# A change to a kernel

A Trainium2 kernel in raw Bass for eight cores. Each change is traced through the code before it is run; then its result is given, and at the end why.

## The inputs

From the reference program:

~~~python
kernel_name = 'mk_adaln_d2_jaxref_r8_90e687'
~~~

The reference program's inputs, by name, type and shape, before any split over the cores:

~~~text
L0_attn_X: float32 [16, 512, 128]
L0_attn_W_q: float32 [128, 256]
L0_attn_W_k: float32 [128, 256]
L0_attn_W_v: float32 [128, 256]
L0_attn_W_o: float32 [256, 128]
L0_attn_lambda_q1: float32 [8, 16]
L0_attn_lambda_k1: float32 [8, 16]
L0_attn_lambda_q2: float32 [8, 16]
L0_attn_lambda_k2: float32 [8, 16]
L0_attn_rms_scale: float32 [32]
L0_ffn_m1: float32 [128, 64]
L0_ffn_m2: float32 [64, 8, 64]
L0_ffn_mb: float32 [8, 64]
L0_ffn_w1: float32 [128, 8, 64]
L0_ffn_w2: float32 [64, 8, 128]
L0_ffn_b2: float32 [128]
L0_c: float32 [16, 128]
L0_wmod: float32 [128, 768]
L1_attn_W_qkv: float32 [128, 3072]
L1_attn_W_out: float32 [1024, 128]
L1_ffn_wqkv: float32 [2, 128, 1536]
L1_ffn_q_scale: float32 [2, 64]
L1_ffn_k_scale: float32 [2, 64]
L1_ffn_wo: float32 [2, 512, 128]
L1_ffn_ln_g: float32 [2, 128]
L1_ffn_ln_b: float32 [2, 128]
L1_ffn_w1: float32 [2, 128, 682]
L1_ffn_b1: float32 [2, 682]
L1_ffn_w2: float32 [2, 341, 128]
L1_ffn_b2: float32 [2, 128]
L1_c: float32 [16, 128]
L1_wmod: float32 [128, 768]
~~~

## The kernel

This version passes the check below. Parts that the changes do not touch are left out, as marked.

~~~python
from contextlib import ExitStack
import numpy as np
import concourse.bass as bass
from concourse import mybir
from concourse.alu_op_type import AluOpType as ALU
ACT = mybir.ActivationFunctionType
AX = mybir.AxisListType
F32 = mybir.dt.float32
BF16 = mybir.dt.bfloat16
I32 = mybir.dt.int32
CORES = 8
P = 128
B_ALL, N, D = 16, 512, 128
B = B_ALL // CORES
NT = N // P
EPS = 1e-5
NEG = -1e30
H0, DH0 = 8, 16
LAMBDA_INIT = 0.8
FB, FX, FL = 8, 64, 64
H1, DH1 = 16, 64
DEPTH, HW, DHW, WIN = 2, 8, 64, 64
INNER = HW * DHW
HID = int(D * 4 * 2 / 3)
QK_SCALE = 8.0
NEWTON = 3
RSQRT = 1 + 3 * NEWTON
GUESS = float(0x5F3759DF)
CH = [min(P, HID - c * P) for c in range(-(-HID // P))]
NC = len(CH)
HEADS = 8
EXTRA = 65
PROB_SLOTS, TURN_SLOTS, BLANK_SLOTS = 4, 4, 4
TURN_LAG_QK = {False: 3, True: 6}
NORM_LAG = 5
TURN_LAG, MIX_LAG, END_LAG = 2, 4, 5
PAIR_LAG = 2
BEHIND = 65.0
ATT_BASE, ATT_COL = 0.3, 1.5 / 512
def host_tables():
# ... lines 41 to 47 left out
    half = np.arange(0, DHW, 2, dtype=f)
# ... lines 49 to 53 left out
    halves = lambda c, s_: (np.concatenate([c, c], 1).astype(f), np.concatenate([s_, -s_], 1).astype(f))
# ... lines 55 to 65 left out
    halves2 = np.tile(np.concatenate([tri, tri2, low, high], 1), (2, 1))
# ... lines 67 to 75 left out
class Signal:
    def __init__(self, ctx, nc, name, *per):
        self.sem, self.per = ctx.enter_context(nc.semaphore(name)), per
    def at(self, n, r=0):
        assert 1 <= n <= self.per[r], (n, r, self.per)
        return sum(self.per[:r]) + n
class Shape:
    def __init__(self, parts, local, out):
        self.parts, self.local, self.out = parts, local, out
        self.chains = HEADS * parts
        self.cells = []
        self.order = [1, 2, 3, 0] if local else list(range(NT))
        for qt in self.order:
            n = self.keys(qt)[1]
            m = min(4, N // n)
            self.cells += [(qt, c, m) for c in range(0, self.chains, m)]
        self.pairs = [(qt, p) for qt in self.order for p in range(self.chains // 2)]
        self.group = 4 * parts
        self.groups = NT * HEADS // 4
    def keys(self, qt):
        if self.local:
            return (0, P) if qt == 0 else (P * qt - WIN, P + WIN)
        return 0, P * (qt + 1)
    def tile(self, c):
        return c // 8 if self.parts == 2 else c // 2
    def blocks(self, i):
        qt, c0, m = self.cells[i]
        if self.local and qt:
            return [(c0 + u, 2 * P * u + P * e, qt - 1 + e) for u in range(m) for e in range(2)]
        n = self.keys(qt)[1]
        return [(c0 + u, n * u + P * kt, kt) for u in range(m) for kt in range(qt + 1)]
    def probs_at(self, i, u):
        qt = self.cells[i][0]
        n = self.keys(qt)[1]
        at = 2 * P * u + WIN if self.local and qt else n * u
        return slice(at, at + n)
    def pair(self, i, u):
        qt, c0, _ = self.cells[i]
        return self.pairs.index((qt, (c0 + u) // 2))
    def last_cell(self, pair):
        return max(i for i, (_, _, m) in enumerate(self.cells) for u in range(m) if self.pair(i, u) == pair)
    def group_of(self, i):
        qt, c0, _ = self.cells[i]
        return self.order.index(qt) * 2 + c0 // self.group
    def first(self, i):
        return self.cells[i][1] % self.group == 0
    def last(self, i):
        return (self.cells[i][1] + self.cells[i][2]) % self.group == 0
class Pairs:
    def __init__(self, pairs):
        self.pairs = pairs
        self.kinds = [[(3, 0)], [(2, 0), (0, 3 * P)], [(1, 0)]]
        self.cells = [(p, kind) for p in range(pairs) for kind in range(3)]
    def items(self, i):
        return [(qt, at, P * (qt + 1)) for qt, at in self.kinds[self.cells[i][1]]]
    def blocks(self, i):
        return [(qt, at + P * kt, kt) for qt, at, _ in self.items(i) for kt in range(qt + 1)]
    def last(self, i):
        return self.cells[i][1] == 2
FULL0 = Shape(2, False, 2 * DH0)
PAIR1 = Pairs(HEADS // 2)
LOCAL = Shape(1, True, DHW)
ROUNDS = [FULL0, PAIR1, PAIR1, LOCAL, LOCAL]
def attention_steps(A, weight=1.0):
    steps = [("att", ATT_BASE + ATT_COL * A.cells[i][2] * A.keys(A.cells[i][0])[1]) for i in range(len(A.cells))] + [("att", 0.8)] * END_LAG
    return [(name, weight * w) for name, w in steps]
def pair_steps(A):
    return [("att", 2.6)] * len(A.cells) + [("att", 0.8)] * PAIR_LAG
def proj_steps(local):
    return max(12, 8 + TURN_LAG_QK[local])
def stream_steps():
    steps = [("mod", 2)] * 4 + [("norm", 7), ("turn", 2.72), ("proj", 9.504), ("proj", 7.92)] + attention_steps(FULL0)
# ... lines 148 to 158 left out
STEPS = stream_steps()
def plan():
    ends = []
    for s in range(B):
        at = BEHIND * s
        for name, w in STEPS:
            ends.append((at + w / 2, s, name))
            at += w
    return [(s, name) for _, s, name in sorted(ends, key=lambda e: e[0])]
PLAN = plan()
def weave(streams):
    for s, name in PLAN:
        got = next(streams[s])
        assert got == name, (got, name)
def adaln_kernel(nc, a, out):
    with ExitStack() as ctx:
        def sb(name, shape, dt=F32):
            return ctx.enter_context(nc.sbuf_tensor(name, shape, dt))
        def signal(name, *per):
            return Signal(ctx, nc, name, *(per or (1,)))
        ps = ctx.enter_context(nc.psum_tensor("ps", [P, 8, N], F32))
        ident, identb, shift = sb("ident", [P, P]), sb("identb", [P, P], BF16), sb("shift", [P, 2 * P])
# ... lines 181 to 204 left out
        turns = sb("turns", [P, DEPTH, 4, NT, DHW])
        wqkv, wow = sb("wqkv", [P, DEPTH, 3 * INNER]), sb("wow", [P, DEPTH, 4, D])
        gw1, gw2 = sb("gw1", [P, DEPTH, 2 * HID]), sb("gw2", [P, DEPTH, NC, D])
        class Stream:
            def __init__(self, s):
# ... lines 210 to 219 left out
                self.turn = sb(n("turn"), [P, TURN_SLOTS, N])
                self.probs = sb(n("probs"), [P, PROB_SLOTS, N])
                self.o = sb(n("o"), [P, NT, N])
                self.rr = sb(n("rr"), [P, 2, 8])
                self.sums = sb(n("sums"), [P, HEADS // 2, NT, 2])
                self.st, self.mv = sb(n("st"), [P, NT, 2, 6]), sb(n("mv"), [P, NT, 2])
# ... lines 226 to 229 left out
                self.rot = [(self.o if u < NT else self.probs)[:, u % NT, :] for u in range(2 * NT)]
                self.sq = self.blank[:, :, :, :].rearrange("p (s c) e n -> p s (c e n)", s=2)
                self.spread = self.blank[:, 0:2, :, :].rearrange("p s e n -> p (s e n)")
                self.parts = self.hT[:, :].rearrange("p (u d) -> p u d", u=2)
                self.oT = self.q
                self.lrT = self.k[0:FL + 1, 0, :]
                self.eq, self.mask, self.hid0 = (self.probs[:, i, :] for i in range(3))
                self.aT = self.q
                self.gel, self.hid = self.q[:, 0:NC, :], self.k[:, 0:NC, :]
                pairs = [0 if A is PAIR1 else len(A.pairs) for A in ROUNDS]
                cells = [len(A.cells) for A in ROUNDS]
                banks = [len(A.cells) * (2 if A is PAIR1 else 1) for A in ROUNDS]
                self.x_loaded = signal(n("x_loaded"), 16)
                self.stored = signal(n("stored"), 16)
                self.stat = signal(n("stat"), 4, 4, 4, 4, 8, 8)
                self.aggr = signal(n("aggr"), *[4] * 6)
                self.var_eps = signal(n("var_eps"), *[1] * 6)
                self.rstd_done = signal(n("rstd_done"), *[1] * 6)
                self.xhat = signal(n("xhat"), 4, 4, 4, 4, 8, 8)
                self.turned = signal(n("turned"), 1, 1, 1, 0, 1, 1)
                self.h_ready = signal(n("h_ready"), 1, 1, 1, 0, 1, 1)
                self.proj = signal(n("proj"), 6, 12, 12, 12, 12)
                self.v_ready = signal(n("v_ready"), 2, 4, 4, 4, 4)
                self.q0_ready = signal(n("q0_ready"), 2)
                self.k0_ready = signal(n("k0_ready"), 2)
                self.prod = signal(n("prod"), 0, 16, 16, 16, 16)
                self.rotated = signal(n("rotated"), 0, 16, 16, 16, 16)
                self.turned_qk = signal(n("turned_qk"), 0, 8, 8, 8, 8)
                self.qk_ready = signal(n("qk_ready"), 0, 8, 8, 8, 8)
                self.v_ones = signal(n("v_ones"), 1, 1)
                self.squared = signal(n("squared"), 8, 8)
                self.ss = signal(n("ss"), 8, 8)
                self.ss_kept = signal(n("ss_kept"), *[1] * 4)
                self.rn_step = signal(n("rn_step"), *[RSQRT] * 4)
                self.normed = signal(n("normed"), 8, 8)
                self.blanked = signal(n("blanked"), *pairs)
                self.scores = signal(n("scores"), *banks)
                self.maxed = signal(n("maxed"), *banks)
                self.exped = signal(n("exped"), *banks)
                self.turned_p = signal(n("turned_p"), *banks)
                self.copied = signal(n("copied"), *cells)
                self.mixed = signal(n("mixed"), *cells)
                self.inverse = signal(n("inverse"), *[A.pairs if A is PAIR1 else A.groups * A.parts for A in ROUNDS])
                self.spread_done = signal(n("spread_done"), *[A.pairs if A is PAIR1 else 0 for A in ROUNDS])
                self.copied1 = signal(n("copied1"), *[len(A.cells) if A is PAIR1 else 0 for A in ROUNDS])
                self.o_ready = signal(n("o_ready"), *[A.pairs if A is PAIR1 else A.groups for A in ROUNDS])
                self.o_joined = signal(n("o_joined"), FULL0.groups)
                self.edged = signal(n("edged"), 1, 1)
                self.o_squared = signal(n("o_squared"))
                self.o_ss = signal(n("o_ss"))
                self.o_ms = signal(n("o_ms"))
                self.rms_step = signal(n("rms_step"), RSQRT)
                self.o_scaled = signal(n("o_scaled"))
                self.o_turned = signal(n("o_turned"), 2, 0, 0, 4, 4)
                self.oT_act = signal(n("oT_act"), 1, 0, 0, 2, 2)
                self.oT_dve = signal(n("oT_dve"), 1, 0, 0, 2, 2)
                self.out = signal(n("out"), *[1] * 5)
# ... lines 287 to 310 left out
            def bank(self, n):
                return ps[:, self.base + n, :]
            def tiles(self, n):
                return self.bank(n).rearrange("p (t d) -> p t d", t=NT)
# ... lines 315 to 331 left out
        loaded = {part: ctx.enter_context(nc.semaphore("loaded_" + part)) for part in loads}
        s_const, s_silu, s_modc, s_mod, s_gate, s_lam, s_masks, s_wo0, s_turns = (ctx.enter_context(nc.semaphore("s_" + w)) for w in (
            "const", "silu", "modc", "mod", "gate", "lam", "masks", "wo0", "turns"))
        CONSTS = 6 + 2 * B
        GATED = 3 + 4
        block = ctx.enter_context(nc.Block())
        def wait_loaded(eng, part):
            eng.wait_ge(loaded[part], 16 * len(loads[part]))
        def issue(eng, part):
            for dst, src in loads[part]:
                eng.dma_start(dst, src).then_inc(loaded[part], 16)
        @block.sync
        def _(sp):
# ... lines 345 to 356 left out
        def pe_norm_turn(pe, st, n, xhats, bank):
            pe.wait_ge(st.xhat.sem, st.xhat.at(xhats, n))
            for t in range(NT):
                ins = pe.transpose(st.bank(bank)[:, t * P:(t + 1) * P], st.tmp[:, t, :], ident[:, :])
            ins.then_inc(st.turned.sem, 1)
        def pe_scores(pe, st, A, r, i):
# ... lines 363 to 365 left out
            if i >= 2:
                pe.wait_ge(st.exped.sem, st.exped.at(i - 1, r))
            pe.wait_ge(st.blanked.sem, st.blanked.at(A.pair(i, m - 1) + 1, r))
            mask = band[:, P + WIN - n:] if A.local else causal
            w = mask.shape[1]
            for u in range(m):
                pe.matmul(bank[:, u * n:(u + 1) * n], st.blank[:, A.pair(i, u) % BLANK_SLOTS, (c0 + u) % 2, :], st.k[:, A.tile(c0 + u), k0:k0 + n], start=True, stop=False)
                ins = pe.matmul(bank[:, (u + 1) * n - w:(u + 1) * n], identb[:, :], mask, start=False, stop=True)
            ins.then_inc(st.scores.sem, 1)
        def pe_turn(pe, st, A, r, i):
            pe.wait_ge(st.exped.sem, st.exped.at(i + 1, r))
            if i >= 1:
                pe.wait_ge(st.copied.sem, st.copied.at(i, r))
            for b, (_, at, _) in enumerate(A.blocks(i)):
                ins = pe.transpose(st.bank(2)[:, b * P:(b + 1) * P], st.probs[:, i % PROB_SLOTS, at:at + P], ident[:, :])
            ins.then_inc(st.turned_p.sem, 1)
        def pe_mix(pe, st, A, r, i, v):
            w = A.out + 1
            if i == 0:
                pe.wait_ge(st.v_ones.sem, st.v_ones.at(1, min(r, 1)))
            pe.wait_ge(st.copied.sem, st.copied.at(i + 1, r))
            if A.first(i) and i:
                pe.wait_ge(st.o_ready.sem, st.o_ready.at(A.group_of(i), r))
            blocks = A.blocks(i)
            for b, (c, _, kt) in enumerate(blocks):
# ... lines 391 to 394 left out
        def pe_attention(pe, st, A, r, v):
            for i in range(len(A.cells) + END_LAG):
                if i < len(A.cells):
                    pe_scores(pe, st, A, r, i)
                if 0 <= i - MIX_LAG < len(A.cells):
                    pe_mix(pe, st, A, r, i - MIX_LAG, v)
                if 0 <= i - TURN_LAG < len(A.cells):
                    pe_turn(pe, st, A, r, i - TURN_LAG)
                yield "att"
        def pe_pair_scores(pe, st, A, r, k):
            pair, first = A.cells[k][0], 2 * k
            if k >= 2:
                pe.wait_ge(st.copied1.sem, st.copied1.at(k - 1, r))
            if k >= 1:
                pe.wait_ge(st.copied.sem, st.copied.at(k, r))
            for qt, at, n in A.items(k):
                for e in range(2):
                    half = slice(64 * e, 64 * e + 64)
                    pe.matmul(st.bank((first + e) % 3)[:, at:at + n], st.q[half, pair, qt * P:(qt + 1) * P], st.k[half, pair, 0:n], start=True, stop=False)
                for h in range(2):
                    for e in range(2):
                        half, to = slice(64 * e, 64 * e + 64), at + n - P + WIN * h
                        ins = pe.matmul(st.bank((first + e) % 3)[:, to:to + WIN], picks[h][half, :], steps[h][half, :], start=False, stop=(h == 1))
                        if h and qt == A.items(k)[-1][0]:
                            ins.then_inc(st.scores.sem, 1)
        def pe_pair_turn(pe, st, A, r, k):
            for e in range(2):
                pe.wait_ge(st.exped.sem, st.exped.at(2 * k + e + 1, r))
                for _, at, _ in A.blocks(k):
                    to = at + 2 * P * e if A.last(k) else at
                    ins = pe.transpose(st.bank((2 * k + (0 if A.last(k) else e)) % 3)[:, to:to + P], st.probs[:, 2 * (k % 2) + e, at:at + P], ident[:, :])
                if e or not A.last(k):
                    ins.then_inc(st.turned_p.sem, 1)
        def pe_pair_spread(pe, st, A, r, k):
            pe.wait_ge(st.spread_done.sem, st.spread_done.at(A.cells[k][0] + 1, r))
            for qt in range(NT):
                ins = pe.transpose(st.bank((2 * k + 1) % 3)[:, qt * P:(qt + 1) * P], st.spread[:, qt * P:(qt + 1) * P], ident[:, :])
            ins.then_inc(st.turned_p.sem, 1)
        def pe_pair_mix(pe, st, A, r, k):
            pair = A.cells[k][0]
            pe.wait_ge(st.copied.sem, st.copied.at(k + 1, r))
            if not A.last(k):
                pe.wait_ge(st.copied1.sem, st.copied1.at(k + 1, r))
            if pair and k % 3 == 0:
                pe.wait_ge(st.o_ready.sem, st.o_ready.at(pair, r))
            for qt, at, kt in A.blocks(k):
                for e in range(2):
                    part = st.turn[:, 2 * (k % 2), at + 2 * P * e:at + 2 * P * e + P] if A.last(k) else st.turn[:, 2 * (k % 2) + e, at:at + P]
                    ins = pe.matmul(st.bank(3)[64 * e:64 * e + 64, qt * P:(qt + 1) * P], st.v1[:, kt, 2 * pair + e, 0:DH1], part, start=(kt == 0), stop=(kt == qt))
            ins.then_inc(st.mixed.sem, 1)
        def pe_pair_attention(pe, st, A, r):
            pe.wait_ge(st.qk_ready.sem, st.qk_ready.at(8, r))
            pe.wait_ge(st.v_ready.sem, st.v_ready.at(4, r))
            for k in range(len(A.cells) + PAIR_LAG):
                if k >= 2 and A.last(k - 2):
                    pe_pair_spread(pe, st, A, r, k - 2)
                if 0 <= k - 1 < len(A.cells):
                    pe_pair_turn(pe, st, A, r, k - 1)
                if k >= PAIR_LAG:
                    pe_pair_mix(pe, st, A, r, k - PAIR_LAG)
                if k < len(A.cells):
                    pe_pair_scores(pe, st, A, r, k)
                yield "att"
        def pe_pair_out(pe, st, A, r, wo):
            pe.wait_ge(st.o_ready.sem, st.o_ready.at(A.pairs, r))
            for qt in range(NT):
                for f in range(A.pairs):
                    ins = pe.matmul(st.bank(0)[:, qt * P:(qt + 1) * P], st.oT[:, f, qt * P:(qt + 1) * P], wo[:, f, :], start=(f == 0), stop=(f == A.pairs - 1))
            ins.then_inc(st.out.sem, 1)
            yield "out"
        def pe_flip_out(pe, st, A, r, wo):
# ... lines 466 to 470 left out
            yield "flip"
            pe.wait_ge(st.oT_act.sem, st.oT_act.at(blocks // 2, r))
            pe.wait_ge(st.oT_dve.sem, st.oT_dve.at(blocks // 2, r))
            for qt in range(NT):
                for f in range(blocks):
# ... lines 476 to 499 left out
        def pe_mod_rows(pe):
            for b in range(B):
                for n, (l, seg) in enumerate(((0, 2), (0, 5), (1, 2), (1, 5), (1, 3), (1, 4))):
                    to = ps[:, 5 + b, n * D:(n + 1) * D] if n < 4 else ps[:, 7, (2 * b + n - 4) * D:(2 * b + n - 3) * D]
                    ins = pe.matmul(to, cT[:, l, b:b + 1].to_broadcast([P, P]), wmod[l][:, seg * D:(seg + 1) * D], start=True, stop=True)
            ins.then_inc(s_mod, 1)
        def pe_stream(pe, st):
# ... lines 507 to 584 left out
            for l in range(DEPTH):
# ... lines 586 to 600 left out
                yield from pe_attention(pe, st, LOCAL, r, st.v1)
                pe.wait_ge(st.o_ready.sem, st.o_ready.at(LOCAL.groups, r))
                yield from pe_flip_out(pe, st, LOCAL, r, wow[:, l])
                pe.wait_ge(st.y_att.sem, st.y_att.at(1, l))
# ... lines 605 to 629 left out
        def _(pe):
            wait_loaded(pe, "first")
            pe.wait_ge(s_silu, 4)
            for l in range(2):
                for n, seg in enumerate((0, 1, 3, 4)):
                    ins = pe.matmul(ps[:, 4, (4 * l + n) * B:(4 * l + n + 1) * B], wmod[l][:, seg * D:(seg + 1) * D], cT[:, l, :], start=True, stop=True)
            ins.then_inc(s_modc, 1)
            pe.wait_ge(s_const, CONSTS)
            weave([pe_stream(pe, st) for st in streams])
        def act_norm_end(act, st, n, bank, scale, bias):
            act.wait_ge(st.turned.sem, st.turned.at(1, n))
            act.activation(st.hT[:, :], st.bank(bank), ACT.Identity, bias=bias, scale=scale).then_inc(st.h_ready.sem, 1)
        def act_attention(act, st, A, r):
            for i in range(len(A.cells) + END_LAG):
                t = i - TURN_LAG
                if 0 <= t < len(A.cells):
                    act.wait_ge(st.turned_p.sem, st.turned_p.at(t + 1, r))
                    if t >= TURN_SLOTS:
                        act.wait_ge(st.mixed.sem, st.mixed.at(t - TURN_SLOTS + 1, r))
                    n = P * len(A.blocks(t))
                    act.copy(st.turn[:, t % TURN_SLOTS, 0:n], st.bank(2)[:, 0:n]).then_inc(st.copied.sem, 1)
                if i < len(A.cells):
                    qt, c0, m = A.cells[i]
                    n = A.keys(qt)[1]
                    act.wait_ge(st.maxed.sem, st.maxed.at(i + 1, r))
                    if i >= PROB_SLOTS:
                        act.wait_ge(st.turned_p.sem, st.turned_p.at(i - PROB_SLOTS + 1, r))
                    if A.local and i == 0:
                        act.wait_ge(st.edged.sem, st.edged.at(1, r - 3))
                    for u in range(m):
                        col = A.chains * qt + c0 + u
                        ins = act.activation(st.probs[:, i % PROB_SLOTS, A.probs_at(i, u)], st.bank(i % 2)[:, u * n:(u + 1) * n], ACT.Exp, bias=st.nm[:, col:col + 1])
                    ins.then_inc(st.exped.sem, 1)
                yield "att"
        def act_pair_attention(act, st, A, r):
            for k in range(len(A.cells) + PAIR_LAG):
                t = k - 1
                if 0 <= t < len(A.cells):
                    pair = A.cells[t][0]
                    if t >= 2:
                        act.wait_ge(st.turned_p.sem, st.turned_p.at(2 * t - (3 if A.last(t - 2) else 2), r))
                    for e in range(2):
                        act.wait_ge(st.maxed.sem, st.maxed.at(2 * t + e + 1, r))
                        for qt, at, n in A.items(t):
                            col = 2 * (NT * pair + qt) + e
                            ins = act.activation(st.probs[:, 2 * (t % 2) + e, at:at + n], st.bank((2 * t + e) % 3)[:, at:at + n], ACT.Exp,
                                                 bias=st.nm[:, col:col + 1], accum_out=st.sums[:, pair, qt, e:e + 1])
                        ins.then_inc(st.exped.sem, 1)
                    act.wait_ge(st.turned_p.sem, st.turned_p.at(2 * t + 1, r))
                    if t >= 2:
                        act.wait_ge(st.mixed.sem, st.mixed.at(t - 1, r))
                    act.copy(st.turn[:, 2 * (t % 2), :], st.bank(2 * t % 3)).then_inc(st.copied.sem, 1)
                yield "att"
        def act_flip(act, st, A, r):
            for f in range(0, HEADS * A.out // P, 2):
                act.wait_ge(st.o_turned.sem, st.o_turned.at(f + 1, r))
                act.copy(st.oT[:, f, :], st.bank(f)).then_inc(st.oT_act.sem, 1)
            yield "flip"
            yield "out"
        def act_project(act, st, r, local):
            for n in range(proj_steps(local)):
                if local and n < 8:
                    act.wait_ge(st.proj.sem, st.proj.at(n + 1, r))
                    if n >= 2:
                        act.wait_ge(st.ss.sem, st.ss.at(n - 1, r - 3))
                    act.activation(st.sq[:, n % 2, :], st.bank(n % 3), ACT.Square).then_inc(st.squared.sem, 1)
                if 8 <= n < 12:
                    act.wait_ge(st.proj.sem, st.proj.at(n + 1, r))
                    act.copy(st.v1[:, n - 8, :, 0:DH1], st.bank(n % 3).rearrange("p (h d) -> p h d", d=DH1)).then_inc(st.v_ready.sem, 1)
                u = n - TURN_LAG_QK[local]
                if 0 <= u < 8:
                    act.wait_ge(st.turned_qk.sem, st.turned_qk.at(u + 1, r))
                    act.copy((st.k if u < NT else st.q)[:, :, u % NT * P:(u % NT + 1) * P], st.bank(3).rearrange("p (f n) -> p f n", n=P)).then_inc(st.qk_ready.sem, 1)
                yield "proj"
        def act_stream(act, st):
# ... lines 705 to 721 left out
            act.wait_ge(st.o_joined.sem, st.o_joined.at(FULL0.groups))
            act.activation(st.probs[:, 0:2, :].rearrange("p s (t n) -> p (s t) n", n=256), st.o[:, :, 0:256], ACT.Square).then_inc(st.o_squared.sem, 1)
            yield "rms"
            yield "scale"
# ... lines 726 to 729 left out
            act.wait_ge(st.f_low.sem, st.f_low.at(1))
            act.copy(st.lrT[0:FL, :], st.bank(0)[0:FL, :]).then_inc(st.f_lowc.sem, 1)
            act.copy(st.lrT[FL:FL + 1, :], one[FL:FL + 1, :].to_broadcast([1, N])).then_inc(st.f_lowc.sem, 1)
            yield "low"
            for t in range(NT):
# ... lines 735 to 737 left out
                act.wait_ge(st.f_turned.sem, st.f_turned.at(t + 1))
                act.copy(st.aT[:, :, t * P:(t + 1) * P], st.bank(2).rearrange("p (j n) -> p j n", j=4)).then_inc(st.f_aT.sem, 1)
                yield "lift"
            yield "ffn"
# ... lines 742 to 751 left out
            for l in range(DEPTH):
                r = 3 + l
                act.wait_ge(st.y_turned.sem, st.y_turned.at(1, l))
                act.copy(st.hT[0:64, :], st.bank(2)[0:64, :]).then_inc(st.y_shift.sem, 1)
                act.copy(st.hT[64:128, 1:N], st.bank(2)[64:128, 0:N - 1]).then_inc(st.y_shift.sem, 1)
                act.copy(st.hT[64:128, 0:1], zero[64:128, :]).then_inc(st.y_shift.sem, 1)
                yield "shift"
                yield from act_project(act, st, r, True)
# ... lines 760 to 772 left out
        def _(act):
            wait_loaded(act, "first")
            act.activation(cE[:, :, :], cT[:, :, :], ACT.Exp, scale=-1.0).then_inc(s_silu, 1)
            act.wait_ge(s_lam, 3)
            act.activation(lamd[:, :, :], lamd[:, :, :], ACT.Exp).then_inc(s_lam, 1)
            act.wait_ge(s_const, CONSTS)
            weave([act_stream(act, st) for st in streams])
        def pool_rstd(pool, st, n):
            pool.wait_ge(st.aggr.sem, st.aggr.at(4, n))
            pool.tensor_tensor(st.var[:, :], st.mv[:, :, 1], epsc[:, :].to_broadcast([P, NT]), ALU.add).then_inc(st.var_eps.sem, 1)
            pool.wait_ge(st.var_eps.sem, st.var_eps.at(1, n))
            pool.tensor_tensor(st.rstd[:, :], st.var[:, :], mhalf[:, :].to_broadcast([P, NT]), ALU.pow).then_inc(st.rstd_done.sem, 1)
        def pool_attention(pool, st, A, r):
            def blank(p):
                qt, pair = A.pairs[p]
                if p >= BLANK_SLOTS:
                    pool.wait_ge(st.scores.sem, st.scores.at(A.last_cell(p - BLANK_SLOTS) + 1, r))
                if r:
                    pool.wait_ge(st.qk_ready.sem, st.qk_ready.at(NT + qt + 1, r))
                keep = parts8[:, 2 * (pair % 4):2 * (pair % 4) + 2] if A.parts == 2 else heads2
                pool.tensor_tensor(st.blank[:, p % BLANK_SLOTS, :, :], st.q[:, A.tile(2 * pair), qt * P:(qt + 1) * P].unsqueeze(1).to_broadcast([P, 2, P]),
                                   keep.unsqueeze(2).to_broadcast([P, 2, P]), ALU.mult).then_inc(st.blanked.sem, 1)
            done = 0
            for i in range(len(A.cells) + END_LAG):
# ... lines 797 to 799 left out
                if A.local and i == 0:
                    pool.wait_ge(st.turned_qk.sem, st.turned_qk.at(8, r))
                    pool.memset(st.probs[:, :, :].rearrange("p s (u n) -> p s u n", u=2)[:, :, :, 0:WIN], 0.0).then_inc(st.edged.sem, 1)
                g = i - END_LAG
                if A.parts == 2 and g >= 0 and A.last(g):
                    qt, g = A.cells[g][0], A.group_of(g)
                    pool.wait_ge(st.o_ready.sem, st.o_ready.at(g + 1, r))
                    both = st.parts[:, g % 2, :].rearrange("p (h s d) -> p h s d", s=2, d=A.out)
                    to = st.o[:, qt, g % 2 * P:(g % 2 + 1) * P].rearrange("p (h d) -> p h d", d=A.out)
                    pool.tensor_tensor(to, both[:, :, 0], both[:, :, 1], ALU.add).then_inc(st.o_joined.sem, 1)
                yield "att"
        def pool_pair_attention(pool, st, A, r):
            for k in range(len(A.cells) + PAIR_LAG):
                if 0 <= k - 1 < len(A.cells) and A.last(k - 1):
                    pair = A.cells[k - 1][0]
                    if pair:
                        pool.wait_ge(st.turned_p.sem, st.turned_p.at(2 * (k - 3), r))
                    pool.wait_ge(st.inverse.sem, st.inverse.at(pair + 1, r))
                    pool.tensor_copy(st.spread.rearrange("p (w d) -> p w d", d=DH1), st.sums[:, pair, :, :].rearrange("p t e -> p (t e)").unsqueeze(2).to_broadcast([P, 2 * NT, DH1])).then_inc(st.spread_done.sem, 1)
                yield "att"
        def pool_project(pool, st, r, local):
            for n in range(proj_steps(local)):
                if n < 8:
                    pool.wait_ge(st.prod.sem, st.prod.at(2 * n + 2, r))
                    pairs = lambda w, e: w.rearrange("p (h two i) -> p h two i", two=2, i=DHW // 2)[:, :, e, :] if local else w.rearrange("p (n two) -> p n two", two=2)[:, :, e]
                    for e in range(2):
                        pool.tensor_tensor(pairs(st.rot[n], e), pairs(st.prods[n % 2][:, 0, :], e), pairs(st.prods[n % 2][:, 1, :], 1 - e), ALU.add).then_inc(st.rotated.sem, 1)
                yield "proj"
        def pool_stream(pool, st):
# ... lines 829 to 892 left out
        def dve_stats(dve, st, n, src, moved=None):
            for t in range(NT):
                if moved is None:
                    dve.bn_stats(st.st[:, t, 0, :], src[:, t, :]).then_inc(st.stat.sem, 1)
                else:
                    dve.bn_stats(st.st[:, t, 0, :], src[:, t, 0:64]).then_inc(st.stat.sem, 1)
                    dve.bn_stats(st.st[:, t, 1, :], moved[:, t, :]).then_inc(st.stat.sem, 1)
            dve.wait_ge(st.stat.sem, st.stat.at(4 if moved is None else 8, n))
            dve.tensor_copy(idle[:, 0:1], mhalf[:, 0:1])
            for t in range(NT):
                dve.bn_aggr(st.mv[:, t, :], st.st[:, t, 0, :] if moved is None else st.st[:, t, :, :]).then_inc(st.aggr.sem, 1)
        def dve_xhat(dve, st, n, src, moved=None):
            dve.wait_ge(st.rstd_done.sem, st.rstd_done.at(1, n))
            halves = ((slice(0, D), src),) if moved is None else ((slice(0, 64), src[:, :, 0:64]), (slice(64, D), moved))
            for t in range(NT):
                for part, w in halves:
                    dve.tensor_scalar(st.tmp[:, t, part], w[:, t, :], st.mv[:, t, 0:1], st.rstd[:, t:t + 1], ALU.subtract, ALU.mult).then_inc(st.xhat.sem, 1)
        def dve_rsqrt(dve, step, r, x, y, t):
            dve.tensor_scalar(y.bitcast(I32), x.bitcast(I32), -0.5, GUESS, ALU.mult, ALU.add).then_inc(step.sem, 1)
            for n in range(NEWTON):
                dve.wait_ge(step.sem, step.at(3 * n + 1, r))
                dve.scalar_tensor_tensor(t, x, -0.5, y, ALU.mult, ALU.mult).then_inc(step.sem, 1)
                dve.wait_ge(step.sem, step.at(3 * n + 2, r))
                dve.tensor_tensor(t, t, y, ALU.mult).then_inc(step.sem, 1)
                dve.wait_ge(step.sem, step.at(3 * n + 3, r))
                dve.scalar_tensor_tensor(y, t, 1.5, y, ALU.add, ALU.mult).then_inc(step.sem, 1)
        def dve_attention(dve, st, A, r):
            for i in range(len(A.cells) + END_LAG):
                e = i - END_LAG
                if e >= 0 and A.last(e):
                    dve_over_sums(dve, st, A, r, e)
                if i < len(A.cells):
                    qt, c0, m = A.cells[i]
                    n = A.keys(qt)[1]
                    col = A.chains * qt + c0
                    dve.wait_ge(st.scores.sem, st.scores.at(i + 1, r))
                    dve.tensor_reduce(st.nm[:, col:col + m], st.bank(i % 2)[:, 0:m * n].rearrange("p (m n) -> p m n", n=n), AX.X, ALU.max, negate=True).then_inc(st.maxed.sem, 1)
                yield "att"
        def dve_over_sums(dve, st, A, r, i):
# ... lines 932 to 936 left out
            dve.wait_ge(st.mixed.sem, st.mixed.at(i + 1, r))
            dve.reciprocal(inv, sums[:, :, A.out]).then_inc(st.inverse.sem, 1)
            dve.wait_ge(st.inverse.sem, st.inverse.at(A.parts * g + 1, r))
            if A.parts == 2:
                second = inv.rearrange("p (h s) -> p h s", s=2)[:, :, 1]
                dve.tensor_tensor(second, second, neglam[:, g % 2 * 4:g % 2 * 4 + 4], ALU.mult).then_inc(st.inverse.sem, 1)
                dve.wait_ge(st.inverse.sem, st.inverse.at(2 * g + 2, r))
                to = st.parts[:, g % 2, :].rearrange("p (c d) -> p c d", d=A.out)
                if g >= 2:
                    dve.wait_ge(st.o_joined.sem, st.o_joined.at(g - 1))
            dve.tensor_tensor(to, sums[:, :, 0:A.out], inv.unsqueeze(2).to_broadcast([P, A.group, A.out]), ALU.mult).then_inc(st.o_ready.sem, 1)
        def dve_pair_attention(dve, st, A, r):
            for k in range(len(A.cells) + PAIR_LAG):
                if k >= 2 and A.last(k - 2):
                    dve.wait_ge(st.turned_p.sem, st.turned_p.at(2 * k - 2, r))
                    dve.tensor_copy(st.turn[:, 2 * (k % 2) + 1, :], st.bank((2 * k - 3) % 3)).then_inc(st.copied1.sem, 1)
                t = k - 1
                if 0 <= t < len(A.cells) and A.last(t):
                    sums = st.sums[:, A.cells[t][0], :, :]
                    dve.wait_ge(st.exped.sem, st.exped.at(2 * t + 2, r))
                    dve.reciprocal(sums, sums).then_inc(st.inverse.sem, 1)
                elif 0 <= t < len(A.cells):
                    dve.wait_ge(st.turned_p.sem, st.turned_p.at(2 * t + 2, r))
                    if t >= 2:
                        dve.wait_ge(st.mixed.sem, st.mixed.at(t - 1, r))
                    dve.tensor_copy(st.turn[:, 2 * (t % 2) + 1, :], st.bank((2 * t + 1) % 3)).then_inc(st.copied1.sem, 1)
                if k >= 2 and A.last(k - 2):
                    pair = A.cells[k - 2][0]
                    dve.wait_ge(st.mixed.sem, st.mixed.at(k - 1, r))
                    dve.wait_ge(st.copied1.sem, st.copied1.at(k - 1, r))
                    dve.tensor_tensor(st.oT[:, pair, :], st.bank(3), st.turn[:, 2 * (k % 2) + 1, :], ALU.mult).then_inc(st.o_ready.sem, 1)
                if k < len(A.cells):
                    pair = A.cells[k][0]
                    for e in range(2):
                        dve.wait_ge(st.scores.sem, st.scores.at(2 * k + e + 1, r))
                        for qt, at, n in A.items(k):
                            col = 2 * (NT * pair + qt) + e
                            ins = dve.tensor_reduce(st.nm[:, col:col + 1], st.bank((2 * k + e) % 3)[:, at:at + n], AX.X, ALU.max, negate=True)
                        ins.then_inc(st.maxed.sem, 1)
                yield "att"
        def dve_flip(dve, st, A, r):
            for f in range(1, HEADS * A.out // P, 2):
                dve.wait_ge(st.o_turned.sem, st.o_turned.at(f + 1, r))
                dve.tensor_copy(st.oT[:, f, :], st.bank(f)).then_inc(st.oT_dve.sem, 1)
            yield "flip"
        def dve_gated(dve, st, n, bank, row):
            dve.tensor_tensor(st.tmp[:, :, :], st.tiles(bank), modb[:, st.s, row:row + 1, :].to_broadcast([P, NT, D]), ALU.mult).then_inc(st.gated.sem, 1)
            dve.wait_ge(st.gated.sem, st.gated.at(1, n))
            dve.tensor_tensor(st.x[:, :, :], st.x[:, :, :], st.tmp[:, :, :], ALU.add).then_inc(st.x_ready.sem, 1)
        def dve_project(dve, st, r, local):
            by_heads = lambda w: w.rearrange("p (h d) -> p h d", d=DHW)
            for n in range(proj_steps(local)):
# ... lines 989 to 991 left out
                if n < 8:
# ... lines 993 to 999 left out
                    for e in range(2):
                        table = turns[:, r - 3, 2 * w + e, t, :] if local else rope[:, e, t, :]
                        dve.scalar_tensor_tensor(by_heads(st.prods[n % 2][:, e, :]), by_heads(st.bank(n % 3)), DH1 ** -0.5 if w and not local else 1.0,
                                                 table.unsqueeze(1).to_broadcast([P, HEADS, DHW]), ALU.mult, ALU.mult).then_inc(st.prod.sem, 1)
                u = n - NORM_LAG
                if local and 0 <= u < 8:
                    half, part = 2 * (r - 3) + u // NT, slice(32 * (u // NT), 32 * (u // NT + 1))
                    if u % NT == 0:
                        dve.wait_ge(st.ss.sem, st.ss.at(u + NT, r - 3))
                        dve.tensor_scalar(st.ssn[:, part], st.ssn[:, part], 1e-24, None, ALU.max).then_inc(st.ss_kept.sem, 1)
                        dve.wait_ge(st.ss_kept.sem, st.ss_kept.at(1, half))
                        dve_rsqrt(dve, st.rn_step, half, st.ssn[:, part], st.rn[:, part], st.nw[:, part])
                        dve.wait_ge(st.rn_step.sem, st.rn_step.at(RSQRT, half))
                    dve.wait_ge(st.rotated.sem, st.rotated.at(2 * u + 2, r))
                    dve.tensor_tensor(by_heads(st.rot[u]), by_heads(st.rot[u]), st.rn[:, 8 * u:8 * u + 8].unsqueeze(2).to_broadcast([P, HEADS, DHW]),
                                      ALU.mult).then_inc(st.normed.sem, 1)
                yield "proj"
        def dve_mod_columns(dve):
            dve.wait_ge(s_modc, 1)
            dve.tensor_copy(modc[:, :, :], ps[:, 4, 0:8 * B].rearrange("p (s b) -> p s b", b=B)).then_inc(s_modc, 1)
            dve.wait_ge(s_modc, 2)
            dve.tensor_scalar(modc[:, 1:8:2, :], modc[:, 1:8:2, :], 1.0, None, ALU.add).then_inc(s_modc, 1)
            dve.wait_ge(s_lam, 4)
            dve.scalar_tensor_tensor(neglam[:, :], lamd[:, 1, :], -LAMBDA_INIT, lamd[:, 0, :], ALU.add, ALU.subtract).then_inc(s_lam, 1)
        def dve_mod_rows(dve):
            dve.wait_ge(s_mod, 1)
            gates = ps[:, 5:5 + B, :].rearrange("p b (n d) -> p b n d", d=D)
            dve.tensor_scalar(sign, gates, 0.0, 2.0, ALU.is_ge, ALU.mult).then_inc(s_gate, 1)
            yield "mod"
            dve.wait_ge(s_gate, 1)
            dve.tensor_scalar(sign, sign, -1.0, None, ALU.add).then_inc(s_gate, 1)
            yield "mod"
            dve.wait_ge(s_gate, 2)
            dve.tensor_tensor(size, gates, sign, ALU.mult).then_inc(s_gate, 1)
            yield "mod"
            dve.wait_ge(s_gate, 3)
            for b in range(B):
                dve.scalar_tensor_tensor(modb[:, b, 0:4, :], size[:, b], 0.25, sign[:, b], ALU.max, ALU.mult).then_inc(s_gate, 1)
            rows1 = ps[:, 7, :].rearrange("p (b n d) -> p b n d", b=B, n=2)
            dve.tensor_copy(modb[:, :, 4, :], rows1[:, :, 0, :]).then_inc(s_gate, 1)
            dve.tensor_scalar(modb[:, :, 5, :], rows1[:, :, 1, :], 1.0, None, ALU.add).then_inc(s_gate, 1)
            wait_loaded(dve, "layer0")
            dve.tensor_scalar(qks[:, :, 1, :], qks[:, :, 1, :], QK_SCALE, None, ALU.mult).then_inc(s_wo0, 1)
            dve.tensor_scalar(wo0[:, :, :], wo0[:, :, :], rmsc, 1.0 - LAMBDA_INIT, ALU.mult, ALU.mult).then_inc(s_wo0, 1)
            yield "mod"
        def dve_stream(dve, st):
# ... lines 1046 to 1065 left out
            dve.wait_ge(st.o_squared.sem, st.o_squared.at(1))
            dve.tensor_reduce(st.ssn[:, 0:32], st.probs[:, 0:2, :].rearrange("p s (g d) -> p (s g) d", d=2 * DH0), AX.X, ALU.add).then_inc(st.o_ss.sem, 1)
            dve.wait_ge(st.o_ss.sem, st.o_ss.at(1))
            dve.tensor_scalar(st.ssn[:, 0:32], st.ssn[:, 0:32], 1.0 / (2 * DH0), EPS, ALU.mult, ALU.add).then_inc(st.o_ms.sem, 1)
            yield "rms"
            dve.wait_ge(st.o_ms.sem, st.o_ms.at(1))
# ... lines 1072 to 1074 left out
            dve.tensor_tensor(heads(st.o[:, :, 0:256]), heads(st.o[:, :, 0:256]),
                              st.rn[:, 0:32].rearrange("p (t h) -> p t h", h=H0).unsqueeze(3).to_broadcast([P, NT, H0, 2 * DH0]), ALU.mult).then_inc(st.o_scaled.sem, 1)
            yield "scale"
            yield from dve_flip(dve, st, FULL0, 0)
# ... lines 1079 to 1090 left out
            for t in range(NT):
                dve.wait_ge(st.f_logit.sem, st.f_logit.at(t + 1))
                dve.tensor_reduce(st.mx[:, 0, :], blocks(st.bank(1)), AX.X, ALU.max).then_inc(st.f_pick.sem, 1)
                dve.wait_ge(st.f_pick.sem, st.f_pick.at(5 * t + 1))
                dve.tensor_tensor(blocks(st.eq), blocks(st.bank(1)), largest(0), ALU.is_equal).then_inc(st.f_pick.sem, 1)
# ... lines 1096 to 1195 left out
def lay_out(g):
# ... lines 1197 to 1199 left out
    twice = lambda v: np.tile(v, P // len(v))[:, None]
# ... lines 1201 to 1232 left out
def kernel(**inputs):
# ... lines 1234 to 1241 left out
    for core in range(CORES):
# ... lines 1243 to 1245 left out
    aps = {n: nc.dram_tensor(f"in_{n}_dram", v.shape, _mybir.dt.from_np(v.dtype), kind="ExternalInput").ap() for n, v in maps[0].items()}
    out = nc.dram_tensor("out_0_dram", (B, N, D), F32, kind="ExternalOutput").ap()
# ... lines 1248 to 1251 left out
~~~

## The check

Each version is built for the chip and then run in the instruction-level simulator with its race detector on. The run must end, and the outputs must be finite and agree with the reference within bounds. A version can fail by a data race, a semaphore race, a deadlock, NaN or inf, wrong values, a read of memory that it has not written, or a refusal by the build. The simulator fills memory that was never written with NaN and refuses most reads of bytes that still belong to an earlier tile. The race detector takes semaphore waits and drains, with what follows from them, as order. Queue order serves between TensorE's matmuls and transposes, except in the row-tile case below; on another engine it does not order a compute instruction's write after an earlier compute instruction's read, whatever the distance. It also counts as data races, when nothing orders them, two engines on one PSUM bank and 32-partition quadrant, reads included; two matmuls from different row tiles of one tiling mode into one bank and quadrant; and two Pool instructions in which different Q7 cores both read or both write the same 16 partitions, the cores being counted from each operand's start partition. A wait on an engine's compute instruction covers its earlier compute instructions. Most reads of SBUF or PSUM bytes last written under another tensor's name are refused, padding included.

## Change 1, to the kernel above

~~~diff
--- before.py
+++ after.py
@@ -132,6 +132,16 @@
         return [(qt, at + P * kt, kt) for qt, at, _ in self.items(i) for kt in range(qt + 1)]
     def last(self, i):
         return self.cells[i][1] == 2
+    def ends(self, i):
+        return sum(self.last(c) for c in range(i))
+    def turns(self, i, n):
+        return 2 * i + (self.ends(i - 1) if i else 0) + n
+    def spread_turn(self, i):
+        return self.turns(i, 2) + 1
+    def copies(self, i):
+        return i + 1 + self.ends(i)
+    def spread_copy(self, i):
+        return self.copies(i) + 1
 FULL0 = Shape(2, False, 2 * DH0)
 PAIR1 = Pairs(HEADS // 2)
 LOCAL = Shape(1, True, DHW)
@@ -239,6 +249,7 @@
                 pairs = [0 if A is PAIR1 else len(A.pairs) for A in ROUNDS]
                 cells = [len(A.cells) for A in ROUNDS]
                 banks = [len(A.cells) * (2 if A is PAIR1 else 1) for A in ROUNDS]
+                ends = [A.pairs if A is PAIR1 else 0 for A in ROUNDS]
                 self.x_loaded = signal(n("x_loaded"), 16)
                 self.stored = signal(n("stored"), 16)
                 self.stat = signal(n("stat"), 4, 4, 4, 4, 8, 8)
@@ -266,12 +277,12 @@
                 self.scores = signal(n("scores"), *banks)
                 self.maxed = signal(n("maxed"), *banks)
                 self.exped = signal(n("exped"), *banks)
-                self.turned_p = signal(n("turned_p"), *banks)
+                self.turned_p = signal(n("turned_p"), *[b + e for b, e in zip(banks, ends)])
                 self.copied = signal(n("copied"), *cells)
                 self.mixed = signal(n("mixed"), *cells)
                 self.inverse = signal(n("inverse"), *[A.pairs if A is PAIR1 else A.groups * A.parts for A in ROUNDS])
                 self.spread_done = signal(n("spread_done"), *[A.pairs if A is PAIR1 else 0 for A in ROUNDS])
-                self.copied1 = signal(n("copied1"), *[len(A.cells) if A is PAIR1 else 0 for A in ROUNDS])
+                self.copied1 = signal(n("copied1"), *[len(A.cells) + A.pairs if A is PAIR1 else 0 for A in ROUNDS])
                 self.o_ready = signal(n("o_ready"), *[A.pairs if A is PAIR1 else A.groups for A in ROUNDS])
                 self.o_joined = signal(n("o_joined"), FULL0.groups)
                 self.edged = signal(n("edged"), 1, 1)
@@ -404,7 +415,7 @@
         def pe_pair_scores(pe, st, A, r, k):
             pair, first = A.cells[k][0], 2 * k
             if k >= 2:
-                pe.wait_ge(st.copied1.sem, st.copied1.at(k - 1, r))
+                pe.wait_ge(st.copied1.sem, st.copied1.at(A.spread_copy(k - 2) if A.last(k - 2) else A.copies(k - 2), r))
             if k >= 1:
                 pe.wait_ge(st.copied.sem, st.copied.at(k, r))
             for qt, at, n in A.items(k):
@@ -418,28 +429,33 @@
                         if h and qt == A.items(k)[-1][0]:
                             ins.then_inc(st.scores.sem, 1)
         def pe_pair_turn(pe, st, A, r, k):
+            blocks = A.blocks(k)
+            pe.wait_ge(st.exped.sem, st.exped.at(2 * k + 2, r))
             for e in range(2):
-                pe.wait_ge(st.exped.sem, st.exped.at(2 * k + e + 1, r))
-                for _, at, _ in A.blocks(k):
-                    to = at + 2 * P * e if A.last(k) else at
-                    ins = pe.transpose(st.bank((2 * k + (0 if A.last(k) else e)) % 3)[:, to:to + P], st.probs[:, 2 * (k % 2) + e, at:at + P], ident[:, :])
-                if e or not A.last(k):
-                    ins.then_inc(st.turned_p.sem, 1)
+                for b, (_, at, _) in enumerate(blocks):
+                    to = 64 * (len(blocks) * e + b)
+                    for h in range(2):
+                        half = slice(64 * h, 64 * h + 64)
+                        ins = pe.transpose(st.bank((2 * k + h) % 3)[:, to:to + 64], st.probs[half, 2 * (k % 2) + e, at:at + P], ident[half, half])
+                        if e and b == len(blocks) - 1:
+                            ins.then_inc(st.turned_p.sem, 1)
         def pe_pair_spread(pe, st, A, r, k):
             pe.wait_ge(st.spread_done.sem, st.spread_done.at(A.cells[k][0] + 1, r))
+            pe.wait_ge(st.copied1.sem, st.copied1.at(A.copies(k), r))
             for qt in range(NT):
                 ins = pe.transpose(st.bank((2 * k + 1) % 3)[:, qt * P:(qt + 1) * P], st.spread[:, qt * P:(qt + 1) * P], ident[:, :])
             ins.then_inc(st.turned_p.sem, 1)
         def pe_pair_mix(pe, st, A, r, k):
             pair = A.cells[k][0]
             pe.wait_ge(st.copied.sem, st.copied.at(k + 1, r))
-            if not A.last(k):
-                pe.wait_ge(st.copied1.sem, st.copied1.at(k + 1, r))
+            pe.wait_ge(st.copied1.sem, st.copied1.at(A.copies(k), r))
             if pair and k % 3 == 0:
                 pe.wait_ge(st.o_ready.sem, st.o_ready.at(pair, r))
-            for qt, at, kt in A.blocks(k):
+            blocks = A.blocks(k)
+            for b, (qt, at, kt) in enumerate(blocks):
                 for e in range(2):
-                    part = st.turn[:, 2 * (k % 2), at + 2 * P * e:at + 2 * P * e + P] if A.last(k) else st.turn[:, 2 * (k % 2) + e, at:at + P]
+                    to = 64 * (len(blocks) * e + b)
+                    part = st.turn[:, 2 * (k % 2):2 * (k % 2) + 2, to:to + 64]
                     ins = pe.matmul(st.bank(3)[64 * e:64 * e + 64, qt * P:(qt + 1) * P], st.v1[:, kt, 2 * pair + e, 0:DH1], part, start=(kt == 0), stop=(kt == qt))
             ins.then_inc(st.mixed.sem, 1)
         def pe_pair_attention(pe, st, A, r):
@@ -667,7 +683,7 @@
                 if 0 <= t < len(A.cells):
                     pair = A.cells[t][0]
                     if t >= 2:
-                        act.wait_ge(st.turned_p.sem, st.turned_p.at(2 * t - (3 if A.last(t - 2) else 2), r))
+                        act.wait_ge(st.turned_p.sem, st.turned_p.at(A.turns(t - 2, 2), r))
                     for e in range(2):
                         act.wait_ge(st.maxed.sem, st.maxed.at(2 * t + e + 1, r))
                         for qt, at, n in A.items(t):
@@ -675,10 +691,13 @@
                             ins = act.activation(st.probs[:, 2 * (t % 2) + e, at:at + n], st.bank((2 * t + e) % 3)[:, at:at + n], ACT.Exp,
                                                  bias=st.nm[:, col:col + 1], accum_out=st.sums[:, pair, qt, e:e + 1])
                         ins.then_inc(st.exped.sem, 1)
-                    act.wait_ge(st.turned_p.sem, st.turned_p.at(2 * t + 1, r))
+                    act.wait_ge(st.turned_p.sem, st.turned_p.at(A.turns(t, 1), r))
                     if t >= 2:
                         act.wait_ge(st.mixed.sem, st.mixed.at(t - 1, r))
-                    act.copy(st.turn[:, 2 * (t % 2), :], st.bank(2 * t % 3)).then_inc(st.copied.sem, 1)
+                        if A.last(t - 2):
+                            act.wait_ge(st.o_ready.sem, st.o_ready.at(A.cells[t - 2][0] + 1, r))
+                    n = P * len(A.blocks(t))
+                    act.copy(st.turn[:, 2 * (t % 2), 0:n], st.bank(2 * t % 3)[:, 0:n]).then_inc(st.copied.sem, 1)
                 yield "att"
         def act_flip(act, st, A, r):
             for f in range(0, HEADS * A.out // P, 2):
@@ -813,7 +832,7 @@
                 if 0 <= k - 1 < len(A.cells) and A.last(k - 1):
                     pair = A.cells[k - 1][0]
                     if pair:
-                        pool.wait_ge(st.turned_p.sem, st.turned_p.at(2 * (k - 3), r))
+                        pool.wait_ge(st.turned_p.sem, st.turned_p.at(A.spread_turn(k - 4), r))
                     pool.wait_ge(st.inverse.sem, st.inverse.at(pair + 1, r))
                     pool.tensor_copy(st.spread.rearrange("p (w d) -> p w d", d=DH1), st.sums[:, pair, :, :].rearrange("p t e -> p (t e)").unsqueeze(2).to_broadcast([P, 2 * NT, DH1])).then_inc(st.spread_done.sem, 1)
                 yield "att"
@@ -946,25 +965,28 @@
                     dve.wait_ge(st.o_joined.sem, st.o_joined.at(g - 1))
             dve.tensor_tensor(to, sums[:, :, 0:A.out], inv.unsqueeze(2).to_broadcast([P, A.group, A.out]), ALU.mult).then_inc(st.o_ready.sem, 1)
         def dve_pair_attention(dve, st, A, r):
+            halves = lambda w: w.rearrange("p (u n) -> p u n", u=2)
             for k in range(len(A.cells) + PAIR_LAG):
+                inverses = st.turn[:, 2 * (k % 2):2 * (k % 2) + 2, 256:512]
                 if k >= 2 and A.last(k - 2):
-                    dve.wait_ge(st.turned_p.sem, st.turned_p.at(2 * k - 2, r))
-                    dve.tensor_copy(st.turn[:, 2 * (k % 2) + 1, :], st.bank((2 * k - 3) % 3)).then_inc(st.copied1.sem, 1)
+                    dve.wait_ge(st.turned_p.sem, st.turned_p.at(A.spread_turn(k - 2), r))
+                    dve.tensor_copy(inverses, halves(st.bank((2 * k - 3) % 3))).then_inc(st.copied1.sem, 1)
                 t = k - 1
-                if 0 <= t < len(A.cells) and A.last(t):
-                    sums = st.sums[:, A.cells[t][0], :, :]
-                    dve.wait_ge(st.exped.sem, st.exped.at(2 * t + 2, r))
-                    dve.reciprocal(sums, sums).then_inc(st.inverse.sem, 1)
-                elif 0 <= t < len(A.cells):
-                    dve.wait_ge(st.turned_p.sem, st.turned_p.at(2 * t + 2, r))
+                if 0 <= t < len(A.cells):
+                    if A.last(t):
+                        sums = st.sums[:, A.cells[t][0], :, :]
+                        dve.wait_ge(st.exped.sem, st.exped.at(2 * t + 2, r))
+                        dve.reciprocal(sums, sums).then_inc(st.inverse.sem, 1)
+                    dve.wait_ge(st.turned_p.sem, st.turned_p.at(A.turns(t, 2), r))
                     if t >= 2:
                         dve.wait_ge(st.mixed.sem, st.mixed.at(t - 1, r))
-                    dve.tensor_copy(st.turn[:, 2 * (t % 2) + 1, :], st.bank((2 * t + 1) % 3)).then_inc(st.copied1.sem, 1)
+                    n = P * len(A.blocks(t))
+                    dve.tensor_copy(st.turn[:, 2 * (t % 2) + 1, 0:n], st.bank((2 * t + 1) % 3)[:, 0:n]).then_inc(st.copied1.sem, 1)
                 if k >= 2 and A.last(k - 2):
                     pair = A.cells[k - 2][0]
                     dve.wait_ge(st.mixed.sem, st.mixed.at(k - 1, r))
-                    dve.wait_ge(st.copied1.sem, st.copied1.at(k - 1, r))
-                    dve.tensor_tensor(st.oT[:, pair, :], st.bank(3), st.turn[:, 2 * (k % 2) + 1, :], ALU.mult).then_inc(st.o_ready.sem, 1)
+                    dve.wait_ge(st.copied1.sem, st.copied1.at(A.spread_copy(k - 2), r))
+                    dve.tensor_tensor(halves(st.oT[:, pair, :]), halves(st.bank(3)), inverses, ALU.mult).then_inc(st.o_ready.sem, 1)
                 if k < len(A.cells):
                     pair = A.cells[k][0]
                     for e in range(2):
~~~

### Trace

1. The diff, in order.
- `Pairs` gains `ends`, `turns`, `spread_turn`, `copies`, `spread_copy`, which are semaphore targets.
- `turned_p` grows by 4 per pair round (24 to 28), and `copied1` grows from 12 to 16.
- `pe_pair_scores`: the `copied1` target for banks of cell k-2.
- `pe_pair_turn`: transposes by query half h into bank (2k+h)%3, with an increment for each half.
- `pe_pair_spread`: a new `copied1` wait. `pe_pair_mix`: a new wait and a two-slot moving operand.
- `act_pair_attention`: new `turned_p` targets, an `o_ready` wait, and a shorter copy.
- `pool_pair_attention`: a new `turned_p` target.
- `dve_pair_attention`: a copy for every cell, inverses in columns 256:512 of two `turn` slots, and a reshaped multiply.

2. Shapes first. A transpose reads `st.probs[half, slot, at:at+P]`, [64,128], with `ident[half, half]`, [64,64] on the same partitions, and writes [128,64]. Cells of kinds 0 and 1 have 4 blocks, so `to` runs to 64*(4+3)=448, ending at 512. Kind 2 has 2 blocks, ending at 256. `part` is [128,2,64], which is 128 moving columns in order (h, j), and this is query 64h+j. The output is 128 wide. The shapes agree.

3. Do two row tiles meet in one bank? Half h uses rows 64h and bank (2k+h)%3, so the two halves of one cell never share a bank. Scores of the same cell put row tile e in bank (2k+e)%3, the same pairing. Scores(k) with e=1 enters bank (2k+1)%3, which turn(k-1) h=0 wrote; `st.copied.at(k, r)` waits for ACT's copy of it. Scores(k) with e=0 enters bank 2k%3, which turn(k-2) h=1 wrote; the `copied1` wait covers it provided that its number is right.

4. `copied1` numbers. DVE at step k does spread copy(k-2), then copy(k-1). The sequence is copy0=1, copy1=2, copy2=3, spread2=4, copy3=5. `copies(3)` = 3+1+`ends(3)`=1 gives 5. `spread_copy(2)` = `copies(2)`+1 = 4. For the last cell, `copies(11)` = 12+3 = 15 and `spread_copy(11)` = 16, within the declared 16. These targets match the increments.

5. `turned_p` numbers. `pe_pair_attention` is not changed: at step k it runs `pe_pair_spread(pe, st, A, r, k - 2)` when cell k-2 is last, then `pe_pair_turn(pe, st, A, r, k - 1)`, mix(k-2), scores(k). Increments by hand:
- step 1, turn(0): 1, 2
- step 2, turn(1): 3, 4
- step 3, turn(2): 5, 6
- step 4, spread(2): 7, then turn(3): 8, 9
- step 5, turn(4): 10, 11
- step 6, turn(5): 12, 13
- step 7, spread(5): 14, then turn(6): 15, 16

6. The formula is `2 * i + (self.ends(i - 1) if i else 0) + n`. `turns(0,1)`=1 and `turns(2,2)`=4+0+2=6, right. `turns(3,1)`=6+`ends(2)`+1. `ends(2)` counts cells 0 and 1, hence 0, giving 7. The real number is 8. `turns(3,2)`=8, and the real one is 9. `turns(4,1)`=8+`ends(3)`+1=10, right. `turns(6,1)`=12+`ends(5)`(=1)+1=14 against a real 15. Thus the target is one low for i = 3, 6, 9, the cells right after a last cell. `spread_turn(2)`=6+1=7 and `spread_turn(5)`=10+1+2+1=14 are right, so Pool's wait stands.

7. Does another wait order ACT's copy at t=3? ACT's stream at step 4 is: wait `turned_p` ≥ `turns(1,2)`=4; wait maxed 7; exp into probs slot 2; wait maxed 8; exp into slot 3, raising `exped` to 8; wait `turned_p` ≥ 7; wait `st.mixed.at(2)`, which is mix(1) at PE step 3; `last(1)` is false, so no `o_ready` wait; then `act.copy(st.turn[:, 2, 0:512], st.bank(0)[:, 0:512])`. Turn(3) on PE first waits for `exped` 8 and then writes bank 0 (6%3) with its h=0 transposes. The value 7 comes from spread(2), issued before turn(3). Mix(1) is earlier too. Nothing that ACT waited for follows turn(3)'s transposes. ACT reads bank 0 while PE writes it on all partitions, so both the bytes and the bank × quadrants are unordered.

8. Does DVE fare better at t=3? It waits for `turned_p` 8, now the h=0 increment, and mix(1), then reads bank 7%3=1. The last h=1 transpose into bank 1 comes after the instruction that raised 8, and its own increment is 9. That read is also uncovered for the last transpose.

9. Could the run stop before reaching this? At PE step 4, spread(2) needs `spread_done` 1 (Pool step 3, after `inverse` 1 from DVE step 3) and `copied1` 3, which DVE raises at step 3 after turn(2)'s 6. Then turn(3) needs `exped` 8, which ACT raises before its new waits. Mix(2) needs `copied` 3 and `copied1` 3. DVE step 4 then sees `mixed` 3 and raises `o_ready` 1, which ACT wants only at t=4. There is no cycle up to the race; lowered targets only weaken waits.

10. Remaining places. Inverses for cell 2 go to slots 0 and 1, columns 256:512, while mix(2) reads only 0:256. ACT's full copy at t=4 into slot 0 waits for `o_ready` 1, and DVE's own full copy at step 5 follows its multiply, whose completion is not in its own waits. DVE waits `mixed.at(3)` there, and `turns(4,2)`=11 comes from turn(4). Turn(4) waits `exped` 10; ACT raises that before its own `o_ready` wait at t=4. PE's step 4 scores do not wait for `o_ready`. So this write after DVE's earlier read of slot 1 may be a second race; PE's `o_ready.at(pair)` wait falls in mix(3), at step 5 after turn(4). It would also be of the data-race kind.

11. Weighing: `turns` is one too low for cells 3, 6, 9, because spread(i-1) is issued before turn(i). The order is missing on every schedule, since the one increment at value 7 always belongs to spread(2). Increments all come from PE in order, so it is not a semaphore race; wrong values would only be the consequence. The forecast is a data race between ACT's copy of bank 0 at t=3 in the first pair round and PE's transposes.

Verdict before the run: it fails with a data race (chance of passing: 2 in 100).

### Result

The version failed with a data race.

~~~text
PsumBankConflict: PSUM bank conflict (core 0): PE WRITE(ps) and the earlier Activation READ(ps) both use PSUM bank 0, partitions 0-31, and nothing orders them: the earlier instruction is Activation instruction #271 and engine PE is only synchronized with Activation instructions through #270.
Prior Instruction I-5949 : ACT TensorCopy wait:S[s0_mixed]>=46 out=[dt.float32@s0_turn_set+1024:[[2048, 128], [1, 512]]] in=[dt.float32@ps_set:[[4096, 128], [1, 512]]]  update:S[s0_copied]++1
Current Instruction I-1804 :  PE Matmult wait:S[s0_exped]>=52 out=[dt.float32@ps_set:[[4096, 128], [1, 64]]] in=[dt.float32@ident_set:[[128, 64], [1, 64]], dt.float32@s0_probs_set+1024:[[2048, 64], [1, 128]]] start_tensor_calc=True stop_tensor_calc=True is_transpose=True tile_size=(64, 128) tile_position=(0, 0) 
~~~

## Trying a fix

Steps 6 and 7 found it. S[s0_mixed]>=46 is FULL0's 44 plus 2, so instruction #271 is ACT's copy at t=3; S[s0_exped]>=52 is 44 plus 8, `pe_pair_turn` of cell 3 writing bank 0. `turns` must count every last cell below i.

~~~diff
--- before.py
+++ after.py
@@ -136,5 +136,5 @@
         return sum(self.last(c) for c in range(i))
     def turns(self, i, n):
-        return 2 * i + (self.ends(i - 1) if i else 0) + n
+        return 2 * i + self.ends(i) + n
     def spread_turn(self, i):
         return self.turns(i, 2) + 1
~~~

`turns(3, 1)` becomes 8 and `turns(3, 2)` 9; cells 6 and 9 are mended alike. `spread_turn` stays 7 and 14, and the last total stays 28. Step 10's possible race looks covered: DVE's `maxed` 10 follows the multiply, ACT's `exped` 10 waits for it, and turn(4) then raises the 11 that DVE needs. The higher targets close no cycle. What remains is a fault at a place the first one hid. Chance of passing: 91 in 100.

The patched version passed the check.

The run confirms the corrected count and that step 10's suspected race is not reported; the patched version was not run on a chip. The patch cures the fault: the targets for cells 3, 6 and 9 now name their own increments. It gives up no overlap that was sound and no part of the change. The same line mends DVE's copy target and ACT's `turns(t - 2, 2)` before the exp, and no printed place is left to mend.

## Why change 1 failed

The deciding rule, that two engines on one PSUM bank and quadrant need an order between them, is stated by the check and the message. Before the change a last cell's turn raised `turned_p` once and its spread once, so every cell took two counts and `2 * t + 1` held for the cell after a spread too.

A chip would be harmed too (not run): the Trainium skill's PSUM page says such an overlap raises a collision error and gives colliding readers mostly wrong data, and even without overlap the copy can take the bank before it is filled.

The trace in hindsight. The forecast before the first run was right; steps 5 to 7 decided it. Step 10 is false in "this write after DVE's earlier read of slot 1 may be a second race". DVE issues the `maxed` increments of cell 4 after the multiply. ACT waits for them before raising `exped` 10, PE waits for that before turn(4), and DVE's copy waits for turn(4), so the read is ordered. The same chain closes cells 7 and 10, and the patched version passed with it unchanged. Step 8's DVE gap holds in the code but the message does not report it; the repair raises that target to 9. No deciding step rested on left-out lines.

To carry over. When one semaphore's targets become a formula over interleaved increments, list the increments in the producer's issue order and compare the formula at the first item after each extra increment, here the cell after a spread.
